# A change to a kernel

A Trainium2 kernel in raw Bass. Each change is traced through the code before it is run; then its result is given, and at the end why.

## The inputs

From the reference program:

~~~python
kernel_name = 'mk_gnn_preln_d4_gnn_r32_ba7d56'
~~~

The reference program's inputs, by name, type and shape:

~~~text
x: float32 [3125, 64]
src: int32 [53125]
dst: int32 [53125]
edge_attr_3: float32 [53125, 3]
edge_attr_64: float32 [53125, 64]
edge_weight: float32 [53125]
L0_gnn_W_self: float32 [64, 64]
L0_gnn_b_self: float32 [64]
L0_gnn_W_neigh: float32 [64, 64]
L0_gnn_b_neigh: float32 [64]
L1_gnn_Wd1: float32 [3, 64]
L1_gnn_bd1: float32 [64]
L1_gnn_g1: float32 [64]
L1_gnn_b1: float32 [64]
L1_gnn_Wd2: float32 [64, 64]
L1_gnn_bd2: float32 [64]
L1_gnn_g2: float32 [64]
L1_gnn_b2: float32 [64]
L1_gnn_W1: float32 [64, 64]
L1_gnn_W2: float32 [64, 64]
L1_gnn_W3: float32 [64, 64]
L2_gnn_u: float32 [16, 64]
L2_gnn_W1: float32 [128, 64]
L2_gnn_b1: float32 [64]
L2_gnn_g1: float32 [64]
L2_gnn_be1: float32 [64]
L2_gnn_W2: float32 [128, 64]
L2_gnn_b2: float32 [64]
L2_gnn_g2: float32 [64]
L2_gnn_be2: float32 [64]
~~~

## The kernel

This version passes the check below. Parts that the changes do not touch are left out, as marked.

~~~python
import numpy as np
import concourse.bass as bass
from concourse import mybir
from contextlib import ExitStack
F32 = mybir.dt.float32
BF16 = mybir.dt.bfloat16
F32R = mybir.dt.float32r
I32 = mybir.dt.int32
U8 = mybir.dt.uint8
U16 = mybir.dt.uint16
U32 = mybir.dt.uint32
ALU = mybir.AluOpType
# ... lines 13 to 15 left out
CH = 512
J = CH // 128
HALF = -(-E // (2 * CH)) * CH
NCH = HALF // CH
NIT = NCH // 2
# ... lines 21 to 29 left out
NQ = NIT // 2
NROW = 2 * NCH
# ... lines 32 to 34 left out
MULTIPLIED = {1: [7, 13, 19, 26, 32, 38, 45, 51], 2: [c for c in range(NCH) if c % 13 in (1, 3, 6, 8, 11)], 3: [c for c in range(NCH) if c % 5 in (1, 3)]}
FETCHED = {layer: [c for c in range(NCH) if c not in some] for layer, some in MULTIPLIED.items()}
# ... lines 37 to 46 left out
def build(nc, T, out):
    ctx = ExitStack()
    with ctx:
        def sb(name, shape, dt=F32):
            return ctx.enter_context(nc.sbuf_tensor(name, shape, dt))
        sems = {}
        def S(name, slot=None):
            key = name if slot is None else f"{name} [{slot}]"
            if key not in sems:
# ... lines 56 to 70 stand in the diff
        def n_chunks(before, n, each=1):
            return past(n + before * NIT, each)
        def n_gathered(layer, n):
            return {0: 0, 1: 0, 2: NQ, 3: NQ + len(FETCHED[2]) // 4}[layer] * 128 + n * 128
        def n_same(chunks, c):
            return sum(1 for other in chunks if other <= c and other % 2 == c % 2)
        def tile(layer, m, u):
            return onehot[layer][(m * NU + u) % len(onehot[layer])]
# ... lines 79 to 81 left out
        def after(layer, m):
            some = MULTIPLIED[layer] + [NCH]
# ... lines 84 to 88 left out
        def n_scanned(layer, n):
            return n_chunks(layer, n)
# ... lines 91 to 94 left out
        def n_in_transposed(layer, n):
            return n_chunks((0, 1, None, 2)[layer], n)
        stages = {
            "PE": ("indices transposed", "edge weights transposed", "edge attrs transposed", "L0 weights transposed", "h0 transposed", "first hist added", "prefix made", "span parts summed", "self made",
                "agg0 transposed a", "neigh made a", "agg0 transposed b", "neigh made b", "h1 transposed a",
                "w2 made a", "w3 made a", "h1 transposed b", "w2 made b", "w3 made b", "w1 made a", "w1 made b",
# ... lines 101 to 129 left out
        d_dram = dram("d_mlp", (128, HALF))
# ... lines 131 to 139 left out
        arena = sb("arena", [128, HALF])
        x = sb("x", [128, NBP, D])
        hT = sb("hT", [128, NPAIR * 128])
        W = sb("W", [128, 12, 128])
        WSELF, WNEIGH, WD2, W1, W2, W3, W1A, W1B, W2A, W2B, WSELF_T, WNEIGH_T = range(12)
        W2NEG = WSELF
# ... lines 146 to 150 left out
        ident = sb("ident", [128, 128])
# ... lines 152 to 174 left out
        ea3 = sb("ea3", [128, NCH, X3])
# ... lines 176 to 184 left out
        P = ctx.enter_context(nc.psum_tensor("psum", [128, 8, 512], F32))
        PF = P[:, :, :].rearrange("p b n -> p (b n)")
        def take(start, whole=arena):
            at = [start]
            def f(n):
                at[0] += n
                assert at[0] <= whole.shape[1]
                return whole[:, at[0] - n:at[0]]
            return f
        a = take(0)
        msg = [a(CH) for _ in range(2)]
        x3t = a(2 * 128)
        mlp = [a(2 * CH) for _ in range(2)]
        square = [a(2 * CH), mlp[1]]
        y1 = [a(CH) for _ in range(2)]
        dout = [a(2 * CH) for _ in range(2)]
        brow3 = a(CH // 2).bitcast(BF16)
        bpart = a(CH // 2).bitcast(BF16)
        bones = a(64).bitcast(BF16)
        bres = a(CH)
        dst_pm, dst_p, dst_b, iota_i = (a(HC).bitcast(I32), a(HC), a(HC), a(128).bitcast(I32))
# ... lines 206 to 215 stand in the diff
        orun = [a(CH) for _ in range(2)]
        ostage1 = [a(2 * J * 3 * D).rearrange("p (h j d) -> p h j d", h=2, j=J) for _ in range(2)]
        distance = {}
        spare_r = rounded_over("rounded_spare", [128, 4 * CH])
        spare = sb("spare", [128, 4 * CH + 2 * CH + 2 * 3 * CH // 4 + 2 * CH + CH])
        kept, exact, spared = take(0, keep_r), take(0, rounded), take(4 * CH, spare)
        parts = {2: [kept(NW).rearrange("p (b d) -> p b d", d=D) for _ in range(2)],
                 3: [exact(NW).rearrange("p (b d) -> p b d", d=D) for _ in range(2)]}
        onehot = {2: [*[kept(2 * CH) for _ in range(3)], *[spare_r[:, n * 2 * CH:(n + 1) * 2 * CH] for n in range(2)],
                      ea3_r[:, :], ostage_r[:, :]], 3: [exact(2 * CH) for _ in range(2 * NU)]}
        over_agg, over_h, over_tabs, over_w1n = (take(NSCRATCH + n, rounded) for n in
                                                 (0, NV * 3, NV * 3 + 2 * NW, NV * 3 + 2 * NW + NBP * 2 * D))
        parts[1] = [over_agg(NW).rearrange("p (b d) -> p b d", d=D) for _ in range(2)]
        onehot[1] = [*onehot[2][3:5], over_agg(2 * CH), *[over_h(2 * CH) for _ in range(3)],
                     *[over_tabs(2 * CH) for _ in range(3)], over_w1n(2 * CH)]
        rowb = [spared(CH).bitcast(U16) for _ in range(2)]
        quarter = [spared(3 * CH // 4).bitcast(U8).rearrange("p (q e) -> p q e", q=3) for _ in range(2)]
        rows = [spared(CH) for _ in range(2)]
# ... lines 234 to 264 left out
        def at(i, k, n=CH):
            return bass.ds(i * (2 * n) + k * n, n)
# ... lines 267 to 271 left out
        def scans_stored(engine, layer):
            for k in range(4 if layer == 2 else 2):
                if layer == 2:
                    engine.wait_ge(S("L2 scan stored", k), past(NIT // 2, 16))
                else:
                    engine.wait_ge(S("scan stored", k), n_scan_stored(layer, NIT))
# ... lines 278 to 280 left out
        def _(sp):
# ... lines 282 to 298 left out
            for hf in range(2):
                sp.dma_start(dst_rows[hf * NCH:hf * NCH + 1, 1:CH + 1], T["dst"][hf * B0:hf * B0 + CH].unsqueeze(0)) \
                    .then_inc(S("dst rows loaded"), 16)
                sp.dma_start(dst_rows[hf * NCH + 1:(hf + 1) * NCH, :],
                             bass.AP(tensor=T["dst"].tensor, offset=hf * B0 + CH - 1,
                                     ap=[[CH, NCH - 1], [1, CH + 1]])).then_inc(S("dst rows loaded"), 16)
            sp.dma_start(dst_pm[0:HR, :], T["dst"].rearrange("(p t) -> p t", p=HR)).then_inc(S("dst by row loaded"), 16)
            sp.wait_ge(*stage("consts cleared"))
            def load_blocks(done, matrices):
                for sl in halves:
                    for slot, m in matrices:
                        sp.dma_start(W[sl, slot, sl], m).then_inc(S(done), 16)
# ... lines 311 to 322 left out
            sp.dma_start(tab[0].rearrange("(b p) d -> p b d", p=128), h[:, 0:NB, :]).then_inc(S("table stored", 0), 16)
            sp.wait_ge(*stage("keep rows made"))
            sp.dma_start(keep_dram.rearrange("h (c e) -> (h c) e", e=CH), keep_rows).then_inc(S("keep rows stored"), 16)
# ... lines 326 to 330 left out
            sp.wait_ge(S("keep rows stored"), 16)
# ... lines 332 to 337 left out
            def store_scan(layer, i, k):
                sp.wait_ge(S("evacuated", k), n_evacuated(layer, i + 1))
                sp.dma_start(scan_rows(layer, i, k), ostage[k][:, :, :, :].rearrange("p h j d -> p h (j d)")) \
                    .then_inc(S("scan stored", k), 16)
            sp.wait_ge(*stage("index parts made"))
            sp.dma_start(src_row.rearrange("h (c e) -> (h c) e", e=CH), row_u).then_inc(S("index parts stored"), 16)
            sp.dma_start(quarter_dram.rearrange("h c q e -> (h c) q e"), quarter_rows) \
                .then_inc(S("index parts stored"), 16)
            def load_rows(layer, m):
# ... lines 347 to 352 left out
                for hf in range(2):
                    sp.dma_start(rowb[m % 2][:, hf * CH:(hf + 1) * CH],
                                 src_row[hf, c * CH:(c + 1) * CH].partition_broadcast(128)) \
                        .then_inc(S(f"L{layer} rows loaded", m % 2), 16)
# ... lines 357 to 363 left out
            sp.wait_ge(S("index parts stored"), 32)
# ... lines 365 to 371 left out
                scans_stored(sp, layer)
                sp.dma_start(tail[:, 0:w], segs[layer][B0 - 1, :].partition_broadcast(128)) \
                    .then_inc(S("tail loaded", layer), 16)
            def node_table(layer, made, src):
                for part, r in PARTS.items():
                    sp.wait_ge(*stage(f"{made} {part}"))
                    sp.dma_start(tab[layer].rearrange("(b p) d -> p b d", p=128)[:, r, :], src[:, r, :]) \
# ... lines 379 to 390 stand in the diff
                sp.wait_ge(S("evacuated", k), n_evacuated(1, i + 1))
# ... lines 392 to 400 stand in the diff
                    load_rows(1, MULTIPLIED[1].index(c + 3) + 2)
                if c in MULTIPLIED[1] and MULTIPLIED[1].index(c) + 2 < len(MULTIPLIED[1]):
                    load_quarters(1, MULTIPLIED[1].index(c) + 2)
            l1_store(NIT - 1, 1)
            sp.wait_ge(*stage("L0 merged b"))
            tail_row(1, 3 * D)
            node_table(2, "w1a copied", tabs[:, :, 0:D])
            sp.wait_ge(S("index parts stored"), 32)
# ... lines 409 to 420 left out
            for c in range(NCH):
                m = MULTIPLIED[2].index(c) if c in MULTIPLIED[2] else None
                if m is not None and m + 2 < len(MULTIPLIED[2]):
                    load_rows(2, m + 2)
                if c + 2 < NCH:
                    load_ea(c + 2)
                if c - 1 in MULTIPLIED[2] and MULTIPLIED[2].index(c - 1) + 2 < len(MULTIPLIED[2]):
                    load_quarters(2, MULTIPLIED[2].index(c - 1) + 2)
            sp.wait_ge(S("L2 onehots used"), len(MULTIPLIED[2]) * NU)
            load_keep()
            with sp.Fori(0, NIT // 2) as n:
                for slot in range(4):
                    i, k = n * 2 + slot // 2, slot % 2
                    sp.wait_ge(S("evacuated", k), n_evacuated(2, i + 1))
                    sp.dma_start(scan_rows(2, i, k), ostage2[slot].rearrange("p h j d -> p h (j d)")) \
                        .then_inc(S("L2 scan stored", slot), 16)
            sp.wait_ge(*stage("L1 tail merged"))
# ... lines 438 to 450 left out
            sp.wait_ge(*stage("L2 merged b"))
# ... lines 452 to 454 left out
            sp.dma_start(out[0:r.stop * 128, :].rearrange("(b p) d -> p b d", p=128), x[:, r, :]) \
                .then_inc(S("out stored"), 16)
            sp.wait_ge(*stage("x4 made b"))
            sp.dma_start(out[r.stop * 128:(NB - 1) * 128, :].rearrange("(b p) d -> p b d", p=128),
                         x[:, r.stop:NB - 1, :]).then_inc(S("out stored"), 16)
            sp.dma_start(out[(NB - 1) * 128:N, :], x[0:NLAST, NB - 1, :]).then_inc(S("out stored"), 16)
            sp.wait_ge(S("out stored"), 48)
        @block.gpsimd
        def _(pool):
            pool.memset(ident[:, :], 0.0).then_inc(S("consts begun"), 1)
# ... lines 465 to 468 left out
            pool.affine_select(out=ident[:, :], in_=ident[:, :], compare_op=ALU.not_equal, fill=1.0, base=0,
                               pattern=[[-1, 128]], channel_multiplier=1).then_inc(S("ident made"), 1)
            pool.affine_select(out=upper[:, :], in_=upper[:, :], compare_op=ALU.is_ge, fill=0.0, base=0,
                               pattern=[[1, 128]], channel_multiplier=-1).then_inc(S("ident made"), 1)
# ... lines 473 to 487 left out
            def first_gathers():
                for n in range(NQ):
                    for m in range(2):
                        for k in range(2):
                            i = n * 2 + m
                            if n:
                                pool.wait_ge(S("L0 msg made", k), past(i - 1))
                            gather_chunk(0, k, i, Gw(k, D, m), S("gathered", 2 * m + k))
            def wide_gathers():
                for g, c in enumerate(FETCHED[1]):
                    pool.wait_ge(S("L1 split", g % 2), past(g // 2))
                    gather_chunk(1, c % 2, c // 2, Gw(g % 2, 2 * D), S("wide gathered", g % 2))
            def last_rows(layer, width):
                scans_stored(pool, layer)
                if layer == 1:
                    pool.wait_ge(S("w1 stored"), 16)
                    for row, table, n in ((span_row, segs[1], 0), (span_w1, w1tab, 1)):
                        pool.indirect_dma_start(
                            out=row, out_offset=None, in_=table,
                            in_offset=bass.IndirectOffsetOnAxis(ap=spanidx[:, n:n + 1], axis=0)) \
                            .then_inc(S("span rows"), 16)
                for part, r in PARTS.items():
                    for b in range(r.start, r.stop):
                        pool.indirect_dma_start(
                            out=agg[:, b * width:(b + 1) * width], out_offset=None, in_=segs[layer],
                            in_offset=bass.IndirectOffsetOnAxis(ap=rowidx[:, b:b + 1], axis=0)) \
                            .then_inc(S(f"last rows {part}"), 16)
            pool.wait_ge(S("table stored", 0), 16)
# ... lines 516 to 518 left out
            pool.wait_ge(S("index parts stored"), 32)
            last_rows(0, D)
            pool.wait_ge(S("table stored", 1), 32)
            wide_gathers()
            last_rows(1, 3 * D)
            pool.wait_ge(S("table stored", 2), 32)
            for g, c in enumerate(FETCHED[2]):
                if g >= 4:
                    read = FETCHED[2][g - 4]
                    pool.wait_ge(S("hidden summed", read % 2), past(n_same(FETCHED[2], read)))
                gather_chunk(2, c % 2, c // 2, Gw(g % 2, D, g // 2 % 2), S("gathered", g % 4))
            last_rows(2, D)
            pool.wait_ge(S("table stored", 3), 32)
            for g, c in enumerate(FETCHED[3]):
                if g >= 4:
                    pool.wait_ge(S("in transposed", g % 2), n_in_transposed(3, (g - 4) // 2 + 1))
# ... lines 535 to 537 left out
        def _(pe):
# ... lines 539 to 554 left out
            pe.wait_ge(S("ident made"), 2)
            pe.wait_ge(*stage("src converted"))
            rows_transposed(src_f, J, 7, "indices transposed")
            pe.wait_ge(S("weight rows loaded"), 32)
            rows_transposed(wgt_rows, J, 1, "edge weights transposed")
            pe.wait_ge(S("attr rows loaded"), 32)
# ... lines 561 to 564 left out
            last.then_inc(stage_of("L0 weights transposed"), 1)
            pe.wait_ge(*stage("L0 weights copied"))
            to_channels(h, "h0 made", "h0 transposed")
            pe.wait_ge(*stage("first onehots made"))
            for t in range(HPRE):
                last = nc.tensor.matmul(P[:, 7, 0:NB], one_p[0:HR, t * 128:(t + 1) * 128],
                                        one_b[0:HR, t * NB:(t + 1) * NB], start=(t == 0), stop=True,
                                        skip_group_check=True)
# ... lines 573 to 600 left out
            def l0_in(i, k):
                pe.wait_ge(S("L0 msg made", k), past(i + 1))
                pe.wait_ge(S("scanned", 1 - k), n_scanned(0, i + k))
# ... lines 604 to 606 left out
            def l0_out(i, k):
                pe.wait_ge(S("scanned", k), n_scanned(0, i + 1))
# ... lines 609 to 612 left out
            def l0_hist(i):
                pe.wait_ge(S("onehots made"), i + 1)
                for t in range(HSTEP):
                    last = nc.tensor.matmul(P[:, 7, 0:NB], one_p[0:HR, t * 128:(t + 1) * 128],
                                            one_b[0:HR, t * NB:(t + 1) * NB], start=False, stop=True,
                                            skip_group_check=True)
# ... lines 619 to 667 left out
            pe.wait_ge(*stage("rows indexed"))
            pe.wait_ge(S("gelu made"), past(events(NIT) + 2))
            pe.wait_ge(S("later weights loaded"), 16 * 16)
            linear(W[:, WSELF_T, :], 4, "self made")
            for part in PARTS:
                to_channels(tmp, f"L0 merged {part}", f"agg0 transposed {part}", part)
                pe.wait_ge(*stage(f"agg0T copied {part}"))
                pe.wait_ge(*stage("x self added"))
                linear(W[:, WNEIGH_T, :], 4, f"neigh made {part}", part)
            for part in PARTS:
                to_channels(h, f"h1 made {part}", f"h1 transposed {part}", part)
                pe.wait_ge(*stage(f"h1T copied {part}"))
                linear(W[:, W2, :], 4, f"w2 made {part}", part)
                linear(W[:, W3, :], 0, f"w3 made {part}", part)
            for part in PARTS:
                pe.wait_ge(*stage(f"w2 copied {part}"))
                linear(W[:, W1, :], 4, f"w1 made {part}", part)
            pe.wait_ge(*stage("w3 copied b"))
            pe.wait_ge(*stage("w1 copied b"))
            def l1_out_m(i, k):
                pe.wait_ge(S("m scanned", k), past(i + 1))
                pe.wait_ge(S("m evacuated", 1 - k), past(i + k))
                for j in range(J):
                    last = nc.tensor.transpose(P[:, 2, j * 128:(j + 1) * 128], mrun[k][:, 1 + j:CH + 1:J], ident[:, :])
                last.then_inc(S("m transposed", k), 1)
            def l1_out(i, k):
                pe.wait_ge(S("scanned", k), n_scanned(1, i + 1))
                pe.wait_ge(S("evacuated", 1 - k), n_evacuated(1, i + k))
                for n, run in enumerate((srun[k], orun[k])):
# ... lines 697 to 725 stand in the diff
                if blocks.start == 0 and hf == 1:
                    pe.wait_ge(S("L1 quarters picked", 0), m + 1)
                for u in blocks:
                    pe.wait_ge(S("L1 ACT onehots made"), m * NU + u + 1)
                    for t in range(2):
                        b = 4 * u + 2 * t
                        for n in range(2 if b < NB else 0):
# ... lines 733 to 736 left out
                    if hf == 1:
                        last.then_inc(S("L1 onehots used"), 1)
                if hf == 0 and blocks.stop == NU:
                    last.then_inc(S("L1 first half multiplied"), 1)
            def l1_multiply_after(c):
                for hf, blocks, ahead in ((0, range(0, 4), 7), (0, range(4, NU), 6), (1, range(0, 4), 4),
                                          (1, range(4, NU), 3)):
# ... lines 744 to 756 stand in the diff
            for part in PARTS:
                to_channels(h, f"h2 made {part}", f"h2 transposed {part}", part)
                pe.wait_ge(*stage(f"h2T copied {part}"))
                linear(W[:, W1A, :], 4, f"w1a made {part}", part)
            pe.wait_ge(*stage("w1a copied b"))
            def multiply(layer, m, hf, bank):
                if m:
                    pe.wait_ge(S(f"L{layer} first quarter copied", hf), m)
                    pe.wait_ge(S(f"L{layer} quarters picked", hf), m)
                for u in range(NU):
                    if u in ACT_U[layer]:
                        pe.wait_ge(S(f"L{layer} ACT onehots made"), m * len(ACT_U[layer]) + ACT_U[layer].index(u) + 1)
                    else:
                        pe.wait_ge(S(f"L{layer} DVE onehots made"), m * len(DVE_U[layer]) + DVE_U[layer].index(u) + 1)
                    for t in range(2):
                        b = 4 * u + 2 * t
                        for n in range(len(parts[layer]) if b < NB else 0):
                            last = nc.tensor.matmul(P[:, bank + t, :],
# ... lines 775 to 781 left out
            def ea_transposes(c):
# ... lines 783 to 785 left out
                for j in range(J):
                    last = nc.tensor.transpose(P[:, k, j::J], ea_ring[c % 2][:, j, :, :].rearrange("p h d -> p (h d)"),
                                               ident[:, :])
# ... lines 789 to 804 left out
            pe.wait_ge(*stage("w1a split"))
# ... lines 806 to 820 left out
            with pe.Fori(0, NIT) as i:
                for k in range(2):
                    pe.wait_ge(S("scanned", k), n_scanned(2, i + 1))
# ... lines 824 to 849 left out
            def l3_out(i, k):
                pe.wait_ge(S("scanned", k), n_scanned(3, i + 1))
# ... lines 852 to 855 left out
            def l3_in(c):
                g = FETCHED[3].index(c)
                pe.wait_ge(S("gathered", g % 4), n_gathered(3, g // 4 + 1))
                if g >= 2:
                    before = FETCHED[3][g - 2]
                    pe.wait_ge(S("scanned", before % 2), n_scanned(3, before // 2 + 1))
# ... lines 862 to 864 left out
            pe.wait_ge(*stage("h3 split"))
# ... lines 866 to 877 left out
        def _(act):
# ... lines 879 to 881 left out
            def evacuate(layer, i, k, bank):
                act.wait_ge(S("out transposed", k), n_out_transposed(layer, i + 1))
                act.wait_ge(S("scan stored", k), n_scan_stored(layer, i))
# ... lines 885 to 913 left out
            def second_gelus(n, slot, event):
                act.wait_ge(S("d stored", slot), past(n, 16))
# ... lines 916 to 918 left out
                act.dma_start(d_dram[:, bass.ds((n * 2 + slot) * (2 * CH), 2 * CH)], dout[slot]) \
                    .then_inc(S("d stored", slot), 16)
# ... lines 921 to 960 left out
            for slot in range(2):
                act.wait_ge(S("d stored", slot), past(NQ, 16))
# ... lines 963 to 967 left out
            def l1_evacuate_m(i, k):
                act.wait_ge(S("m transposed", k), past(i + 1))
                act.wait_ge(S("scan stored", k), n_scan_stored(1, i))
# ... lines 971 to 976 left out
            def l1_negate(c):
                i, k = c // 2, c % 2
                act.wait_ge(S("m scanned", k), past(i))
                nc.scalar.activation(neg[k], keep[:, at(i, k)], ACT.Copy, scale=BIG, bias=-BIG) \
                    .then_inc(S("neg made", k), 1)
            def l1_split(c):
                g = FETCHED[1].index(c)
                act.wait_ge(S("wide gathered", g % 2), n_gathered(1, g // 2 + 1))
                if g >= 2:
                    before = FETCHED[1][g - 2]
                    act.wait_ge(S("in transposed", before % 2), n_in_transposed(1, before // 2 + 1))
                nc.scalar.activation(wsplit[g % 2].rearrange("p (n r d) -> p r n d", n=2, d=D),
                                     Gring[g % 2][:, :].rearrange("p (r n d) -> p r n d", n=2, d=D), ACT.Copy) \
                    .then_inc(S("L1 split", g % 2), 1)
            def l1_onehot(m, u):
                made = m * NU + u
                if u == 0:
                    act.wait_ge(S("L1 rows loaded", m % 2), 32 * (m // 2 + 1))
                if made:
                    act.wait_ge(S("L1 ACT onehots made"), made)
                nc.scalar.activation(distance[1][0], rowb[m % 2], ACT.Abs, bias=rowcol[:, 1, u:u + 1]) \
                    .then_inc(S("L1 distances made"), 1)
                act.wait_ge(S("L1 distances made"), made + 1)
                if n_used(1, m, u):
                    act.wait_ge(S("L1 onehots used"), n_used(1, m, u))
                nc.scalar.activation(tile(1, m, u), distance[1][0], ACT.Relu, scale=-1.0, bias=1.0) \
                    .then_inc(S("L1 ACT onehots made"), 1)
            def l1_onehots_after(c):
                for u in reversed(range(NU)):
                    if c + 12 - u in MULTIPLIED[1] and c + 12 - u != MULTIPLIED[1][0]:
                        l1_onehot(MULTIPLIED[1].index(c + 12 - u), u)
# ... lines 1008 to 1010 left out
            def l1_first_quarter(m, hf):
                if hf == 0:
                    act.wait_ge(S("L1 first half multiplied"), m + 1)
                    if m >= 2:
                        before = MULTIPLIED[1][m - 2]
                        act.wait_ge(S("in transposed", before % 2), n_in_transposed(1, before // 2 + 1))
                else:
                    act.wait_ge(S("L1 onehots used"), (m + 1) * NU)
                nc.scalar.activation(rows[m % 2][halves[hf], :], P[0:64, 5, :], ACT.Copy) \
                    .then_inc(S("L1 first quarter copied", hf), 1)
            act.wait_ge(*stage("h1 split"))
            for u in range(NFIRST):
                l1_onehot(0, u)
            act.wait_ge(S("table stored", 1), 32)
            act.wait_ge(S("w1 stored"), 16)
            l1_negate(0)
# ... lines 1027 to 1041 stand in the diff
                l1_evacuate_m(c // 2, c % 2)
            l1_evacuate(NIT - 1, 1)
            act.wait_ge(*stage("merge diffs made"))
            nc.scalar.activation(factors, factors, ACT.Exp).then_inc(stage_of("merge factors made"), 1)
            for part in PARTS:
                copy_channels(hT, "h2 transposed", "h2T copied", part)
                copy_nodes(tabs[:, :, 0:D], 4, "w1a made", "w1a copied", part)
            def distances_and_onehots(layer, m):
                made = m * len(ACT_U[layer])
                temps = distance[layer]
                act.wait_ge(S(f"L{layer} rows loaded", m % 2), 32 * (m // 2 + 1))
# ... lines 1053 to 1067 left out
            def first_quarter(layer, m, hf, bank):
# ... lines 1069 to 1079 left out
            def l2_chunk(c):
# ... lines 1081 to 1083 left out
                if c in FETCHED[2]:
                    act.wait_ge(S("hidden summed", k), past(n_same(FETCHED[2], c)))
# ... lines 1086 to 1091 left out
            for m, c in enumerate(MULTIPLIED[2]):
                if m >= 2:
                    act.wait_ge(S("rows added"), m - 1)
# ... lines 1095 to 1107 left out
            def l2_evacuate(n, slot):
                i, k = n * 2 + slot // 2, slot % 2
                act.wait_ge(S("out transposed", k), n_out_transposed(2, i + 1))
                act.wait_ge(S("L2 scan stored", slot), past(n, 16))
# ... lines 1112 to 1138 left out
            for m, c in enumerate(MULTIPLIED[3]):
                if m >= 2:
                    before = MULTIPLIED[3][m - 2]
                    act.wait_ge(S("scanned", before % 2), n_scanned(3, before // 2 + 1))
# ... lines 1143 to 1151 left out
        def _(dve):
# ... lines 1153 to 1193 left out
            dve.wait_ge(S("src rows loaded"), 32)
            step(v.tensor_copy(src_f, src_rows))
            dve.sem_inc(stage_of("src converted"), 1)
            dve.wait_ge(S("dst rows loaded"), 64)
# ... lines 1198 to 1201 left out
            dve.sem_inc(stage_of("keep rows made"), 1)
            step(v.memset(ones[:, :], 1.0))
            dve.wait_ge(S("ident made"), 2)
# ... lines 1205 to 1245 left out
            dve.sem_inc(stage_of("index parts made"), 1)
# ... lines 1247 to 1270 left out
            def l0_message(n, m, k):
                i = n * 2 + m
                dve.wait_ge(S("gathered", 2 * m + k), n_gathered(0, n + 1))
                dve.wait_ge(S("in transposed", k), n_in_transposed(0, i))
                v.tensor_tensor(msg[k].rearrange("p (j h d) -> p j h d", h=2, d=D), Gw(k, D, m),
                                wgt[:, :, :].rearrange("p j (h c) -> p j h c", h=2)[:, :, :, bass.ds(i * 2 + k, 1)]
                                .to_broadcast([128, J, 2, D]), ALU.mult).then_inc(S("L0 msg made", k), 1)
            def l0_scan(i, k):
                dve.wait_ge(S("in transposed", k), n_in_transposed(0, i + 1))
                dve.wait_ge(S("scanned", 1 - k), n_scanned(0, i + k))
                dve.wait_ge(S("out transposed", k), n_out_transposed(0, i))
                v.tensor_tensor_scan(scanb[k][:, :], keep[:, at(i, k)], P[:, 5, :],
                                     scanb[1 - k][:, CH - 1:CH], ALU.mult, ALU.add).then_inc(S("scanned", k), 1)
# ... lines 1284 to 1344 left out
            dve.sem_inc(stage_of("rows indexed"), 1)
# ... lines 1346 to 1360 left out
            def merge_sum(layer, factor, done=None, then=None):
# ... lines 1362 to 1367 left out
                for part, r in PARTS.items():
                    dve.wait_ge(S(f"last rows {part}"), n_last_rows(layer, part))
                    step(v.tensor_tensor(aggs[:, r, :], aggs[:, r, :], bc(factor, r), ALU.mult))
                    step(v.tensor_tensor(tmp[:, r, :], tmp[:, r, :], aggs[:, r, :], ALU.add))
# ... lines 1372 to 1375 left out
            merge_sum(0, invdeg[:, :], "L0 merged")
# ... lines 1377 to 1380 left out
            def split_table(layer, table, done):
# ... lines 1382 to 1387 left out
                step(v.tensor_tensor(tmp[:, blocks, :], table, upper[:, blocks, :], ALU.subtract))
# ... lines 1389 to 1391 left out
            def pick(layer, m, hf, bank):
                dve.wait_ge(S(f"L{layer} quarters loaded", m % 2), 32 * (m // 2 + 1))
                dve.wait_ge(S(f"L{layer} first quarter copied", hf), m + 1)
                for q in range(1, 4):
                    picked = v.copy_predicated(rows[m % 2][halves[hf], :], quarter[m % 2][halves[hf], q - 1, :],
                                               P[halves[q % 2], bank + q // 2, :])
                    if q < 3:
# ... lines 1399 to 1443 stand in the diff
                if c:
                    l1_sums(c - 1)
                for hf, ahead in ((0, 5), (1, 2)):
                    if c + ahead in MULTIPLIED[1]:
                        pick(1, MULTIPLIED[1].index(c + ahead), hf, 5)
            l1_sums(NCH - 1)
            def twice(vector):
# ... lines 1451 to 1455 left out
            dve.wait_ge(S("span rows"), 32)
            step(v.tensor_tensor(fA, tail[:, 0:D], span_w1, ALU.add))
            step(v.tensor_tensor(fB, span_row[:, 0:D], span_w1, ALU.add))
            step(v.tensor_tensor(span_max, fA, fB, ALU.max))
            step(v.tensor_tensor(factors.rearrange("p (n d) -> p n d", d=D), factors.rearrange("p (n d) -> p n d", d=D),
                                 twice(span_max), ALU.subtract))
# ... lines 1462 to 1465 left out
            dve.sem_inc(stage_of("L1 tail merged"), 1)
            step(v.tensor_tensor(so, so, tso, ALU.add))
# ... lines 1468 to 1471 left out
            step(v.tensor_tensor(x[:, 0:NB, :], x[:, 0:NB, :], tmp[:, 0:NB, :], ALU.add))
            g = agg.rearrange("p (b d) -> p b d", d=3 * D)
            sB, oB = g[:, :, D:2 * D], g[:, :, 2 * D:3 * D]
            for part, r in PARTS.items():
                dve.wait_ge(S(f"last rows {part}"), n_last_rows(1, part))
# ... lines 1477 to 1481 left out
            def make_onehots(layer, m, blocks):
                dve.wait_ge(S(f"L{layer} rows loaded", m % 2), 32 * (m // 2 + 1))
# ... lines 1484 to 1489 left out
            def edge_stats(c):
                i, k = c // 2, c % 2
                dve.wait_ge(S("hidden made", k), past(i + 1))
                if c in MULTIPLIED[2]:
                    m = MULTIPLIED[2].index(c)
                    dve.wait_ge(S("L2 quarters picked", 1), m + 1)
                    v.scalar_tensor_tensor(arena[:, at(i, k)], arena[:, at(i, k)], 0.0, rows[m % 2], ALU.add, ALU.add) \
                        .then_inc(S("rows added"), 1)
                    dve.wait_ge(S("rows added"), m + 1)
                v.bn_stats(stats[:, c * 6:(c + 1) * 6], arena[:, at(i, k)]).then_inc(S("stats made"), 1)
# ... lines 1500 to 1515 left out
            dve.wait_ge(S("stats made"), NCH)
# ... lines 1517 to 1540 left out
            with dve.Fori(0, NIT) as i:
                for k in range(2):
                    if k == 0:
                        dve.wait_ge(S("edges activated"), i + 1)
                    dve.wait_ge(S("scanned", 1 - k), n_scanned(2, i + k))
                    dve.wait_ge(S("out transposed", k), n_out_transposed(2, i))
                    v.tensor_tensor_scan(scanb[k][:, :], keep[:, at(i, k)], arena[:, at(i, k)],
                                         scanb[1 - k][:, CH - 1:CH], ALU.mult, ALU.add).then_inc(S("scanned", k), 1)
# ... lines 1549 to 1564 left out
            def l3_scan(c):
# ... lines 1566 to 1570 left out
                else:
                    g = FETCHED[3].index(c)
                    dve.wait_ge(S("in transposed", g % 2), n_in_transposed(3, g // 2 + 1))
                    made = P[:, 4 + g % 2, :]
                dve.wait_ge(S("scanned", 1 - k), n_scanned(3, i + k))
                dve.wait_ge(S("out transposed", k), n_out_transposed(3, i))
                v.tensor_tensor_scan(scanb[k][:, :], keep[:, at(i, k)], made,
                                     scanb[1 - k][:, CH - 1:CH], ALU.mult, ALU.add).then_inc(S("scanned", k), 1)
# ... lines 1579 to 1611 left out
~~~

## The check

Each version is built for the chip and then run in the instruction-level simulator with its race detector on. The run must end, and the outputs must be finite and agree with the reference within bounds. A version can fail by a data race, a semaphore race, a deadlock, NaN or inf, wrong values, a read of memory that it has not written, or a refusal by the build. The simulator fills memory that was never written with NaN and refuses most reads of bytes that still belong to an earlier tile.

## Change 1, to the kernel above

~~~diff
--- before.py
+++ after.py
@@ -56,15 +56,14 @@
                 sems[key] = ctx.enter_context(nc.semaphore(key.replace(" ", "_").strip("]").replace("[", "")))
             return sems[key]
         ring_unit = {
-            "L0 msg made": 1, "L1 w2 transposed": 1, "L1 split": 1, "d loaded": 16,
+            "L0 msg made": 1, "L1 w2 transposed": 1, "L1 split": 1,
             "damp made": 1, "diff made": 1,
             "ea product made": 1, "ea transposed": 1, "eaT copied": 1, "eu made": 1,
             "evacuated": 1, "expd made": 1, "hidden made": 1, "hidden summed": 1,
-            "L2 scan stored": 16, "d stored": 16, "in transposed": 1,  "logits made": 1, "m carried": 1,
+            "L2 scan stored": 16, "d stored": 16, "in transposed": 1, "m carried": 1,
             "m evacuated": 1, "m scanned": 1, "m transposed": 1, "neg made": 1,
             "out transposed": 1,
             "s scanned": 1, "scan stored": 16, "scanned": 1,
-              "u made": 1,
         }
         def past(n, each=1):
             return (n + 1) * each
@@ -206,10 +205,10 @@
         one_p = a(HSTEP * 128 // 2).bitcast(BF16)
         one_b = a(HSTEP * NB // 2).bitcast(BF16)
         a = take(0)
-        dch = [a(CH) for _ in range(2)]
+        dch = [a(CH) for _ in range(3)]
         neg = [a(CH) for _ in range(2)]
         soft = [a(2 * CH) for _ in range(2)]
-        val = [a(CH) for _ in range(2)]
+        val = a(CH)
         wsplit = [a(2 * CH) for _ in range(2)]
         mrun = [a(CH + 1) for _ in range(2)]
         srun = [a(CH) for _ in range(2)]
@@ -379,12 +378,12 @@
                         .then_inc(S("table stored", layer), 16)
             tail_row(0, D)
             node_table(1, "w3 copied", tabs)
-            def load_d(i, k):
-                sp.dma_start(dch[k], d_dram[:, at(i, k)]).then_inc(S("d loaded", k), 16)
+            def load_d(c):
+                sp.dma_start(dch[c % 3], d_dram[:, at(c // 2, c % 2)]).then_inc(S("d loaded", c % 3), 16)
             for slot in range(2):
                 sp.wait_ge(S("d stored", slot), past(NQ, 16))
-            for k in range(2):
-                load_d(0, k)
+            for c in range(3):
+                load_d(c)
             sp.wait_ge(*stage("w1 copied b"))
             sp.dma_start(w1tab.rearrange("(b p) d -> p b d", p=128), w1n).then_inc(S("w1 stored"), 16)
             def l1_store(i, k):
@@ -392,9 +391,9 @@
                 sp.dma_start(scan_rows(1, i, k), ostage1[k].rearrange("p h j d -> p h (j d)")) \
                     .then_inc(S("scan stored", k), 16)
             for c in range(NCH):
-                if c + 2 < NCH:
-                    sp.wait_ge(S("u made", c % 2), past(c // 2 + 1))
-                    load_d(c // 2 + 1, c % 2)
+                if c + 3 < NCH:
+                    sp.wait_ge(S("in transposed", c % 2), n_in_transposed(1, c // 2 + 1))
+                    load_d(c + 3)
                 if c:
                     l1_store((c - 1) // 2, (c - 1) % 2)
                 if c + 3 in MULTIPLIED[1] and MULTIPLIED[1].index(c + 3) + 2 < len(MULTIPLIED[1]):
@@ -697,29 +696,36 @@
                     for j in range(J):
                         last = nc.tensor.transpose(P[:, 3 + n, j * 128:(j + 1) * 128], run[:, j::J], ident[:, :])
                 last.then_inc(S("out transposed", k), 1)
-            def l1_in(c):
-                i, k = c // 2, c % 2
+            def l1_logits(c):
+                k, bank = c % 2, 7 * (c % 2)
+                pe.wait_ge(S("d loaded", c % 3), 16 * (c // 3 + 1))
+                pe.wait_ge(S("diff made", k), past(c // 2))
+                nc.tensor.matmul(P[:, bank, :], ident[:, :], dch[c % 3], start=True, stop=True)
                 if c in FETCHED[1]:
                     g = FETCHED[1].index(c)
                     pe.wait_ge(S("L1 split", g % 2), past(g // 2 + 1))
-                    pe.wait_ge(S("logits made", 1 - k), past(i + k))
                     for j in range(J):
-                        last = nc.tensor.transpose(P[:, 0, j::J], wsplit[g % 2][:, j * 128:(j + 1) * 128], ident[:, :])
-                    last.then_inc(S("L1 w2 transposed", k), 1)
-                    pe.wait_ge(S("u made", 1 - k), past(i + k))
-                    for j in range(J):
-                        last = nc.tensor.transpose(P[:, 1, j::J], wsplit[g % 2][:, CH + j * 128:CH + (j + 1) * 128],
-                                                   ident[:, :])
-                    last.then_inc(S("in transposed", k), 1)
+                        last = nc.tensor.matmul(P[:, bank, j::J], wsplit[g % 2][:, j * 128:(j + 1) * 128], ident[:, :],
+                                                start=False, stop=True, skip_group_check=True)
                 else:
                     m = MULTIPLIED[1].index(c)
                     pe.wait_ge(S("L1 quarters picked", 1), m + 1)
-                    pe.wait_ge(S("logits made", 1 - k), past(i + k))
-                    nc.tensor.matmul(P[:, 0, :], W[:, W2NEG, :], rows[m % 2], start=True, stop=True) \
-                        .then_inc(S("L1 w2 transposed", k), 1)
-                    pe.wait_ge(S("u made", 1 - k), past(i + k))
-                    nc.tensor.matmul(P[:, 1, :], W[:, W3, :], rows[m % 2], start=True, stop=True) \
-                        .then_inc(S("in transposed", k), 1)
+                    last = nc.tensor.matmul(P[:, bank, :], W[:, W2NEG, :], rows[m % 2], start=False, stop=True,
+                                            skip_group_check=True)
+                last.then_inc(S("L1 w2 transposed", k), 1)
+            def l1_values(c):
+                k = c % 2
+                pe.wait_ge(S("eu made", 1 - k), past(c // 2 + k))
+                nc.tensor.matmul(P[:, 1, :], ident[:, :], dch[c % 3], start=True, stop=True)
+                if c in FETCHED[1]:
+                    g = FETCHED[1].index(c)
+                    for j in range(J):
+                        last = nc.tensor.matmul(P[:, 1, j::J], wsplit[g % 2][:, CH + j * 128:CH + (j + 1) * 128],
+                                                ident[:, :], start=False, stop=True, skip_group_check=True)
+                else:
+                    last = nc.tensor.matmul(P[:, 1, :], W[:, W3, :], rows[MULTIPLIED[1].index(c) % 2], start=False,
+                                            stop=True, skip_group_check=True)
+                last.then_inc(S("in transposed", k), 1)
             def l1_multiply(m, hf, blocks):
                 if blocks.start == 0 and hf == 0 and m:
                     pe.wait_ge(S("L1 quarters picked", 1), m)
@@ -744,13 +750,14 @@
                     if c + ahead in MULTIPLIED[1]:
                         l1_multiply(MULTIPLIED[1].index(c + ahead), hf, blocks)
             pe.wait_ge(*stage("h1 split"))
-            l1_in(0)
+            l1_logits(0)
             for c in range(NCH):
                 l1_out_m(c // 2, c % 2)
                 if c + 1 < NCH:
-                    l1_in(c + 1)
+                    l1_logits(c + 1)
                 if c:
                     l1_out((c - 1) // 2, (c - 1) % 2)
+                l1_values(c)
                 l1_multiply_after(c)
             l1_out(NIT - 1, 1)
             pe.wait_ge(S("evacuated", 1), n_evacuated(1, NIT))
@@ -1027,15 +1034,15 @@
             l1_negate(1)
             l1_split(0)
             for c in range(NCH):
+                for hf, ahead in ((0, 5), (1, 2)):
+                    if c + ahead in MULTIPLIED[1]:
+                        l1_first_quarter(MULTIPLIED[1].index(c + ahead), hf)
                 act.wait_ge(S("diff made", c % 2), past(c // 2 + 1))
                 nc.scalar.activation(soft[c % 2], soft[c % 2], ACT.Exp).then_inc(S("expd made", c % 2), 1)
                 if c + 1 in FETCHED[1]:
                     l1_split(c + 1)
                 if c + 2 < NCH:
                     l1_negate(c + 2)
-                for hf, ahead in ((0, 5), (1, 2)):
-                    if c + ahead in MULTIPLIED[1]:
-                        l1_first_quarter(MULTIPLIED[1].index(c + ahead), hf)
                 l1_onehots_after(c)
                 if c:
                     l1_evacuate((c - 1) // 2, (c - 1) % 2)
@@ -1399,45 +1406,43 @@
                         step(picked)
                 picked.then_inc(S(f"L{layer} quarters picked", hf), 1)
             split_table(1, h, "h1 split")
+            for slot in range(2):
+                dve.wait_ge(S("d stored", slot), past(NQ, 16))
             step(v.memset(mrun[1][:, CH:CH + 1], -BIG))
             step(v.memset(srun[1][:, CH - 1:CH], 0.0))
             step(v.memset(orun[1][:, CH - 1:CH], 0.0))
             def l1_max(c):
                 i, k = c // 2, c % 2
-                dve.wait_ge(S("d loaded", k), past(i + 1, 16))
-                dve.wait_ge(S("L1 w2 transposed", k), past(i + 1))
-                dve.wait_ge(S("scanned", k), n_scanned(1, i))
-                v.tensor_tensor(soft[k][:, CH:2 * CH], P[:, 0, :], dch[k], ALU.add).then_inc(S("logits made", k), 1)
+                logits = P[:, 7 * k, :]
                 dve.wait_ge(S("m transposed", k), past(i))
                 dve.wait_ge(S("m scanned", 1 - k), past(i + k))
                 v.tensor_copy(mrun[k][:, 0:1], mrun[1 - k][:, CH:CH + 1]).then_inc(S("m carried", k), 1)
-                dve.wait_ge(S("in transposed", k), n_in_transposed(1, i + 1))
-                v.tensor_tensor(val[k], P[:, 1, :], dch[k], ALU.add).then_inc(S("u made", k), 1)
+                dve.wait_ge(S("L1 w2 transposed", k), past(i + 1))
                 dve.wait_ge(S("neg made", k), past(i + 1))
-                dve.wait_ge(S("logits made", k), past(i + 1))
                 dve.wait_ge(S("m carried", k), past(i + 1))
-                v.tensor_tensor_scan(mrun[k][:, 1:CH + 1], neg[k], soft[k][:, CH:2 * CH], mrun[k][:, 0:1],
+                v.tensor_tensor_scan(mrun[k][:, 1:CH + 1], neg[k], logits, mrun[k][:, 0:1],
                                      ALU.add, ALU.max).then_inc(S("m scanned", k), 1)
                 dve.wait_ge(S("m scanned", k), past(i + 1))
+                dve.wait_ge(S("scanned", k), n_scanned(1, i))
                 v.tensor_tensor(soft[k][:, 0:CH], mrun[k][:, 0:CH], mrun[k][:, 1:CH + 1], ALU.subtract)
-                v.tensor_tensor(soft[k][:, CH:2 * CH], soft[k][:, CH:2 * CH], mrun[k][:, 1:CH + 1], ALU.subtract) \
+                v.tensor_tensor(soft[k][:, CH:2 * CH], logits, mrun[k][:, 1:CH + 1], ALU.subtract) \
                     .then_inc(S("diff made", k), 1)
             def l1_sums(c):
                 i, k = c // 2, c % 2
                 damp, num = soft[k][:, 0:CH], soft[k][:, CH:2 * CH]
                 dve.wait_ge(S("expd made", k), past(i + 1))
-                dve.wait_ge(S("u made", k), past(i + 1))
                 v.scalar_tensor_tensor(damp, damp, 1.0, keep[:, at(i, k)], ALU.min, ALU.mult) \
                     .then_inc(S("damp made", k), 1)
-                v.tensor_tensor(val[k], num, val[k], ALU.mult).then_inc(S("eu made", k), 1)
                 dve.wait_ge(S("damp made", k), past(i + 1))
                 dve.wait_ge(S("scanned", 1 - k), n_scanned(1, i + k))
                 dve.wait_ge(S("out transposed", k), n_out_transposed(1, i))
                 v.tensor_tensor_scan(srun[k], damp, num, srun[1 - k][:, CH - 1:CH],
                                      ALU.mult, ALU.add).then_inc(S("s scanned", k), 1)
+                dve.wait_ge(S("in transposed", k), n_in_transposed(1, i + 1))
+                v.tensor_tensor(val, num, P[:, 1, :], ALU.mult).then_inc(S("eu made", k), 1)
                 dve.wait_ge(S("eu made", k), past(i + 1))
                 dve.wait_ge(S("s scanned", k), past(i + 1))
-                v.tensor_tensor_scan(orun[k], damp, val[k], orun[1 - k][:, CH - 1:CH],
+                v.tensor_tensor_scan(orun[k], damp, val, orun[1 - k][:, CH - 1:CH],
                                      ALU.mult, ALU.add).then_inc(S("scanned", k), 1)
             for c in range(NCH):
                 l1_max(c)
~~~

### Trace

1. The hunks in order.
 - `ring_unit` drops "d loaded", "logits made" and "u made".
 - The arena has `dch` with three slots instead of two, and `val` with one instead of two.
 - SP has `load_d(c)` with slot `c % 3`, released by "in transposed" instead of "u made".
 - PE replaces `l1_in` by `l1_logits` (banks 0 and 7) and `l1_values` (bank 1), which add `dch` by matmul.
 - The PE loop calls `l1_values(c)` after `l1_out`.
 - ACT moves `l1_first_quarter` to the top of its trip.
 - DVE adds a "d stored" wait. `l1_max` and `l1_sums` read PSUM directly, and the "scanned" wait moves down.

2. Arena layout, in units of CH.
 - Old: dch 0–2, neg 2–4, soft 4–8, val 8–10, wsplit 10–14. New: dch 0–3, neg 3–5, soft 5–9, val 9–10, wsplit 10–14. The total is equal, so `mrun` and everything after it stay put.
 - Up to 14.5, the layer 0 tenants are msg 0–2, x3t 2–2.5, mlp 2.5–6.5, square[0] 6.5–8.5, y1 8.5–10.5 and dout 10.5–14.5.
 - Could `dch[2]` land on a live x3t or mlp[0]? SP loads only after `sp.wait_ge(S("d stored", slot), past(NQ, 16))` for both slots. Those buffers feed the gelus whose results are stored, so their readers come first.
 - ACT has the same wait before `neg` and `wsplit`. DVE now has it before `soft`, `val` and `mrun`, which begins at 14 and overlaps dout[1]. No early overwrite appears.

3. "d loaded" counts.
 - Without its ring entry it starts at 0. `past(n)` is n+1, which reflects the priming of ring names.
 - The wait is `16 * (c // 3 + 1)`: chunks 0, 1, 2 want 16 on slots 0, 1, 2. Chunk 3 wants 32 on slot 0. The counts agree.
 - A slot is loaded again only after `in transposed` of chunk c, which follows PE's own wait on that load. One DMA per slot is in flight, so a mixed count of 16 cannot arise.
 - `dch[c % 3]` is read by `l1_logits(c)` and later by `l1_values(c)`. The latter's last matmul increments "in transposed". The TensorE page of the Trainium skill has matmuls complete in program order, so both reads are over before the reload.

4. PSUM banks.
 - Out transposes use 2, 3 and 4, and the multiplies use 5 and 6. Logits take 0 and 7, values take 1. Bank 7's histogram belongs to layer 0, and the earlier linears are closed by "w3 copied b" and "w1 copied b".
 - Could PE overwrite logits that DVE still reads? `l1_logits(c)` waits `diff made[k]` for `past(c // 2)`, which is chunk c-2. That increment is on the second subtract, the last reader of the bank. For c=0 and 1 the value 1 is the priming.
 - For bank 1, c=4 waits `eu made[1]` past(2)=3, which is chunk 3. c=5 waits `eu made[0]` past(3)=4, which is chunk 4. That is always c-1, the previous reader. Both banks are released correctly.

5. Accumulation.
 - `matmul(..., ident, dch, start=True)` writes all 512 columns and sets their bits. The strided `j::J` matmuls with `start=False` then add `wsplit.T` into disjoint columns. The PSUM page says a matmul without the first flag adds where the bit is set.
 - In the multiplied branch W2NEG or W3 times `rows` adds over the whole bank. The sums equal the old `P + dch`.
 - A true matmul spreads a NaN over its contraction where a transpose might not. However, `wsplit` is filled whole from gathered rows, `dch` from stored rows, and `ident` is complete, so no unwritten byte is shown entering.

6. The DVE operands.
 - The m scan takes `neg` from SBUF and `logits` from PSUM. The subtract takes `logits` and `mrun`; the product takes `num` and P[:, 1, :]. Each has one PSUM tensor, within VectorE's limit.

7. DVE reuse without the early "scanned" wait.
 - Does `m carried` for chunk c write `mrun[k][:, 0:1]` while chunk c-2's subtract reads it? `l1_sums(c-2)` ran in trip c-1 and waited `expd made` of c-2, which ACT issues after `diff made` of c-2. VectorE is a strict FIFO, so the first subtract is done as well.
 - The same wait covers the m scan's overwrite of columns 1 to CH, and "m transposed" covers PE's read.
 - `soft[k]` is written after `scanned[k]` of c-2, so the sums' reads are over.

8. Single `val`.
 - Chunk c's product could overwrite `val` before chunk c-1's `orun` scan has read it. Earlier in `l1_sums(c)` stands `dve.wait_ge(S("scanned", 1 - k), n_scanned(1, i + k))`, which is chunk c-1. The product comes after that wait. The hazard is ordered.

9. Cycles, first trips.
 - `l1_logits(0)` needs load 0 and split 0, both made before the loops. `l1_max(0)` gives m scanned and diff made. ACT runs Exp and split 1.
 - PE in trip 0 transposes m and makes logits 1, then values 0 with the primed `eu made[1]`. `in transposed` of 0 lets SP load chunk 3. DVE runs `l1_max(1)`, then `l1_sums(0)`, which has values 0.
 - In a middle trip c=10, PE needs m scanned 10, then split 11 (ACT trip 10, wanting values no later than 9), scanned 9 from DVE trip 10, and eu made 9 for values 10. DVE trip 10 needs values 9, from PE trip 9. Every arrow goes backward.
 - Load 11 comes in SP trip 8, after values 8. In the last trip no logits or reload is issued, and `l1_sums(NCH-1)` finds its values from PE's last trip.

10. The moved first quarter.
 - For the multiplied chunk T=13, ACT trip 8 copies the first half, waiting for multiplies PE issued in trips 6 and 7. The second half is copied in trip 11, after PE trips 9 and 10.
 - PE trip c-1 needs nothing from ACT trip c: split c is ACT trip c-1, and the evacuations of c-2 and c-3 are earlier. For T=7 the copy sits in trip 2, before that trip's one-hots, as it did before the move.
 - `rows[m % 2]` is rewritten after "in transposed" of the chunk two multiplied earlier. That increment now follows both its logits and its values matmuls. The rows stay safe.

11. SP stores. SP trip c waits values c, loads, then stores c-1. `l1_evacuate_m(c)` wants the scan stored for c-2, in SP trip c-1, which needs values c-1 and evacuated c-2; both precede ACT's point in trip c. No cycle forms.

12. Weighing. No fault was found in the printed lines. The riskiest new access is `l1_logits` rewriting bank 0 or 7, closed by the `diff made` wait. The next is the single `val`, closed by the `scanned` wait. The unseen lines leave only the priming loop and some one-hot bookkeeping unread. The forecast is that it passes.

Verdict before the run: it passes the check (chance of passing: 84 in 100).

### Result

The version passed the check. It also gave the right result on a Trainium2 chip.

## Why change 1 passed

A near version failed with a data race:

~~~text
RaceCondition: Single-core race (core 0)
WRITE(arena) without proper synchronization with prior op READ(arena) that updates d_stored_1 to 224, but this WRITE only waited on d_stored_1 >= 208. The prior op is SDMA packets on HWDGE queue of Activation (qActDynamicHW) engines 0,1,2,3,4,5,6,7,8,9,10,11,12,13,14,15 (#25 on engine 0).
Prior Instruction I-13943 : ACT DMACopy wait:S[gelu_made]>=105 out=[dt.float32@d_mlp_set+25600:[[26624, 128], [1, 1024]]] in=[dt.float32@arena_set+6400:[[26624, 128], [1, 1024]]] queue=qActDynamicHW mode=Copy oob_is_err=True cce_op=AluOpType.bypass single_packet=False ant_dge_precooked=True  update:S[d_stored_1]+=16
[cut]
~~~

From that version to this one:

~~~diff
--- before.py
+++ after.py
@@ -1407,4 +1407,6 @@
                 picked.then_inc(S(f"L{layer} quarters picked", hf), 1)
             split_table(1, h, "h1 split")
+            for slot in range(2):
+                dve.wait_ge(S("d stored", slot), past(NQ, 16))
             step(v.memset(mrun[1][:, CH:CH + 1], -BIG))
             step(v.memset(srun[1][:, CH - 1:CH], 0.0))
~~~

The place where the near version broke is the reuse of layer 0's arena by DVE. In units of CH, `dout[1]` covers 12.5 to 14.5, which is columns 6400 to 7423. `mrun[0]` starts at 14, column 7168, so its first columns lie under the last layer 0 store from `dout[1]`.

Before the change, `l1_max` opened with `dve.wait_ge(S("d loaded", k), past(i + 1, 16))`. SP issues those loads only after both "d stored" waits, so that wait also covered `mrun`. The change removes it from DVE. The copy into `mrun[k][:, 0:1]` now comes first, behind only "m transposed" and "m scanned", which chunk 0 meets by priming. "L1 w2 transposed" is waited for only after that copy.

The added `dve.wait_ge(S("d stored", slot), past(NQ, 16))` restores the order. In the near version, which lacks it, the reader is the ACT DMA from arena offset 6400, 1024 columns, updating `d_stored_1` to 224; the write had waited only for 208, one store short. The message as cut does not name the writer; the `mrun[0]` copy of chunk 0 is likely.

The rule comes from the DMA page: only the full increment of a DMA's semaphore says that it is done. ACT and SP have their own "d stored" waits.

The trace in hindsight. The forecast was right. Step 2 decided it: it placed `mrun` at 14, saw that it "overlaps dout[1]", and closed this with DVE's new "d stored" wait. It did not say that the removed "d loaded" wait had protected the same bytes, and the last step ranked `l1_logits` as riskiest instead.

No step about addresses, counts or order is false here.

Step 2's claim that the buffers feed the stored gelus and the priming used in steps 3, 4 and 9 rest on left-out lines, so step 12 says too much when it leaves "only the priming loop and some one-hot bookkeeping" unread. The pass settles in the simulator the doubts about banks 0, 1 and 7, the single `val`, and the trip order.

To carry over. When a change removes an engine's wait on loaded data, check whether that wait also ordered the engine's first writes after an earlier phase's DMA reads of the same arena columns, and find the wait that now does so.
